# A change to a kernel

A Trainium2 kernel in raw Bass. Each change is traced through the code before it is run; then its result is given, and at the end why.

## The inputs

The reference program's inputs, by name, type and shape:

~~~text
L0_attn_x: float32 [4, 2048, 256]
L0_attn_fwd_in_W: float32 [1024, 256]
L0_attn_fwd_conv_w: float32 [512, 4]
L0_attn_fwd_conv_b: float32 [512]
L0_attn_fwd_xproj_W: float32 [48, 512]
L0_attn_fwd_dt_W: float32 [512, 16]
L0_attn_fwd_dt_b: float32 [512]
L0_attn_fwd_A_log: float32 [512, 16]
L0_attn_fwd_D: float32 [512]
L0_attn_fwd_out_W: float32 [256, 512]
L0_attn_bwd_in_W: float32 [1024, 256]
L0_attn_bwd_conv_w: float32 [512, 4]
L0_attn_bwd_conv_b: float32 [512]
L0_attn_bwd_xproj_W: float32 [48, 512]
L0_attn_bwd_dt_W: float32 [512, 16]
L0_attn_bwd_dt_b: float32 [512]
L0_attn_bwd_A_log: float32 [512, 16]
L0_attn_bwd_D: float32 [512]
L0_attn_bwd_out_W: float32 [256, 512]
L0_attn_proj_W: float32 [256, 512]
L0_attn_proj_b: float32 [256]
L0_ffn_routing_W: float32 [8, 256]
L0_ffn_expert_bias: float32 [8]
L0_ffn_sW1: float32 [256, 128]
L0_ffn_sb1: float32 [128]
L0_ffn_sW2: float32 [128, 256]
L0_ffn_sb2: float32 [256]
L0_ffn_rW1: float32 [8, 256, 128]
L0_ffn_rb1: float32 [8, 128]
L0_ffn_rW2: float32 [8, 128, 256]
L0_ffn_rb2: float32 [8, 256]
~~~

## The kernel

This version passes the check below. Parts that the changes do not touch are left out, as marked.

~~~python
from contextlib import ExitStack
import numpy as np
import concourse.bass as bass
from concourse import mybir
F32 = mybir.dt.float32
ALU = mybir.AluOpType
ACT = mybir.ActivationFunctionType
AX = mybir.AxisListType
BATCH, SEQ, DM = 4, 2048, 256
DI, NST, TAPS, RANK = 512, 16, 4, 16
NEXP, HID = 8, 128
P = 128
T = 512
TB = T // P
NCH = SEQ // T
NCHUNK = BATCH * NCH
NT = DI // P
STEPS = NT * NST
PAIRS = STEPS // 2
MS = NST // 2
EPS = 1e-5
UNIT = 256
EALL = NEXP + 1
XPM = 3 * NST
FW = 4 * DI + NT * TAPS * P
GROUPS = STEPS // 4
RING = 8
P_GROUPS = 2
U_RING = 2
DA_VEC, DA_POOL = 3, 2
SUB = P // 4
def by_pool(s):
    return s % 4 >= 2
VEC_STEPS = [s for s in range(STEPS) if not by_pool(s)]
POOL_STEPS = [s for s in range(STEPS) if by_pool(s)]
VEC_K = {s: k for k, s in enumerate(VEC_STEPS)}
POOL_K = {s: k for k, s in enumerate(POOL_STEPS)}
def table(*entries):
    out = {}
    for slot, name in entries:
        out.setdefault(slot, []).append(name)
    return out
PE_SLOTS = table(
    (0, "x0"), (3, "c0"), (5, "x1"), (8, "c1"), (10, "x2"), (13, "c2"), (15, "x3"), (18, "c3"), (23, "xp"),
    (25, "dt0"), (25, "dt1"), (25, "dt2"), (25, "dt3"), (29, "w0"), (31, "w1"), (33, "w2"), (35, "w3"),
    (37, "z0"), (38, "z1"), (39, "z2"), (40, "z3"))
EMPTIED_BY = {"x": "X", "c": "V", "z": "Z", "d": "L"}
PROJ_PE = {7: 0, 9: 1, 11: 2, 13: 3}
PROJ_ACT = {12: 0, 14: 1, 16: 2, 18: 3}
ACT_SLOTS = table(
    (5, "X0"), (8, "V0"), (10, "X1"), (13, "V1"), (15, "X2"), (18, "V2"), (20, "X3"), (23, "V3"), (24, "SX"),
    (27, "XP"), (31, "L0"), (31, "L1"), (31, "L2"), (31, "L3"), (41, "Z0"), (42, "Z1"), (43, "Z2"), (44, "Z3"),
    (46, "SZ"))
DVE_SLOTS = table((31, "dx0"), (33, "dx1"), (35, "dx2"), (37, "dx3"))
GATE_SLOTS = {5: 3, 21: 0, 37: 1, 53: 2}
GATE_AT = {3: 1, 0: 2, 1: 3, 2: 4}
POOL_SLOTS = table(
    (3, "hs0"), (8, "hl2"), (8, "hs1"), (13, "hl3"), (13, "hs2"), (18, "hs3"), (51, "hl0"), (51, "hl1"))
MOE_PE = table((17, "tr"), (19, "lg"), *[(s, f"up{g}") for g, s in enumerate((21, 24, 27, 30, 32))], (34, "ct"),
               *[(s, f"cb{g}") for g, s in enumerate((44, 46, 48, 50))], *[(53 + k, f"dn{k}") for k in range(5)])
MOE_ACT = table((17, "n0"), (17, "n1"), (22, "xt"), (26, "h0"), (26, "h1"), (29, "h2"), (29, "h3"), (31, "sp"), (32, "h4"), (32, "h5"),
                (35, "h6"), (35, "h7"), (37, "h8"), (39, "ct"), (46, "SH"), (STEPS + 2, "n2"), (STEPS + 2, "n3"))
MOE_DVE = table((9, "b0"), (9, "b1"), (9, "v0"), (9, "v1"), (21, "lg"), (22, "q1"),
                (22, "q2"), (23, "q3"), (24, "q4"), (25, "q5"), (26, "q6"), (28, "q7"),
                *[(s, f"m{g}") for g, s in enumerate((46, 48, 50, 52))], (60, "s2"),
                (60, "b2"), (60, "b3"), (61, "v2"), (61, "v3"))
MOE_POOL = table((3, "a1"), (5, "a2"), (9, "g1"), (9, "e1"), (9, "r1"), (9, "k1"), (31, "p1"), (33, "p2"), (61, "g2"), (61, "e2"), (61, "r2"), (61, "k2"))
def places(slots):
    names = [name for s in sorted(slots) for name in slots[s]]
    return {name: k + 1 for k, name in enumerate(names)}
PE_AT, ACT_AT, DVE_AT, POOL_AT = (places(x) for x in (PE_SLOTS, ACT_SLOTS, DVE_SLOTS, POOL_SLOTS))
MPE_AT, MACT_AT, MDVE_AT, MPOOL_AT = (places(x) for x in (MOE_PE, MOE_ACT, MOE_DVE, MOE_POOL))
def build(nc, a):
    with ExitStack() as ctx:
        def sb(name, shape, dt=F32):
            return ctx.enter_context(nc.sbuf_tensor(name, shape, dt))
        def sem(name):
            return ctx.enter_context(nc.semaphore(name))
# ... lines 79 to 90 left out
        w1 = wbuf[:, :].rearrange("p (k e h) -> p k e h", k=2, e=EALL)
# ... lines 92 to 99 left out
        before = sb("before", [P, 2 * NEXP * NEXP])
# ... lines 101 to 119 left out
        carry = sb("carry", [P, 2, 2])
        stage = sb("stage", [P, 2, DM])
        def bank(name, n=1):
            return ctx.enter_context(nc.psum_tensor(name, [P, n * T], F32))
# ... lines 124 to 127 left out
        fb = bank("fb")
        mb = bank("mb")
        def carve(source, *shapes):
            out, at = [], 0
            for shape in shapes:
                size = int(np.prod(shape))
                letters = "abc"[:len(shape)]
                view = source[:, at:at + size]
                if len(shape) > 1:
                    view = view.rearrange(f"p ({' '.join(letters)}) -> p {' '.join(letters)}",
                                          **{x: n for x, n in zip(letters, shape)})
                out.append(view)
                at += size
            return out
        LARGE = ((2, DM), (2, DM), (2, DM), (2, DM))
        SMALL = ((2, 2, 6), (2, 2, 2), (2, 2), (2, 2), (2, 2), (2, NEXP), (2 * NEXP,), (2 * NEXP,),
# ... lines 144 to 146 left out
            def __init__(self, k, large, hid, small, comb_t, mb):
                self.s_a, self.s_b, self.s_x, self.x1 = large
                self.x1_t = self.s_b
                (self.stats, self.mv, self.veps, self.rstd, self.shift, self.logit, self.soft, self.root,
                 self.cmp_gt, self.cmp_ge, self.rank, self.chosen, self.comb) = small
                self.hid, self.comb_t, self.mb = hid, comb_t, mb
                self.m_pe, self.m_act = sem(f"m_pe{k}"), sem(f"m_act{k}")
                self.m_dve, self.m_pool = sem(f"m_dve{k}"), sem(f"m_pool{k}")
                self.s_mload, self.s_out = sem(f"s_mload{k}"), sem(f"s_out{k}")
# ... lines 156 to 171 left out
        s_gate = sem("s_gate")
        s_proj, s_staged = sem("s_proj"), sem("s_staged")
        s_pe, s_act, s_dve, s_pool = sem("s_pe"), sem("s_act"), sem("s_dve"), sem("s_pool")
        s_xload, s_fw, s_crow = sem("s_xload"), sem("s_fw"), sem("s_crow")
        s_b, s_b_ps = sem("s_b"), sem("s_b_ps")
        s_c = [sem(f"s_c{q}") for q in range(4)]
        s_kept = [sem(f"s_kept{i}") for i in range(NT)]
        s_dt_s = [sem("s_dt_s0"), sem("s_dt_s1")]
        s_dtx_s = [sem("s_dtx_s0"), sem("s_dtx_s1")]
        s_w1, s_w2l = sem("s_w1"), sem("s_w2l")
        s_store = [sem("s_store0"), sem("s_store1")]
        s_passed = sem("s_passed")
        s_w, s_w2, s_w3, s_wt = sem("s_w"), sem("s_w2"), sem("s_w3"), sem("s_wt")
        s_set_pe, s_set_act, s_set_dve, s_set_pool = (sem(f"s_set_{e}") for e in ("pe", "act", "dve", "pool"))
        PER = {id(s_exp): STEPS, id(s_u_vec): len(VEC_STEPS), id(s_u): GROUPS, id(s_scan): STEPS, id(s_mul): GROUPS,
               id(s_sum): GROUPS, id(s_b_ps): GROUPS, id(s_keep): GROUPS, id(s_gate): NT, id(s_proj): NT,
               id(s_staged): NT, id(s_pe): len(PE_AT), id(s_act): len(ACT_AT), id(s_dve): len(DVE_AT),
               id(s_pool): len(POOL_AT), id(s_xload): 16, id(s_fw): 16, id(s_crow): 16, id(s_b): 16,
               id(s_store[0]): 32, id(s_store[1]): 32, id(s_w1): 16, id(s_w2l): 16}
        PER.update({id(x): 16 for x in s_c})
        PER.update({id(x): 32 for x in (*s_kept, *s_dt_s, *s_dtx_s)})
        for x in (set0, set1):
            PER.update({id(x.m_pe): len(MPE_AT), id(x.m_act): len(MACT_AT), id(x.m_dve): len(MDVE_AT),
                        id(x.m_pool): len(MPOOL_AT), id(x.s_mload): 48, id(x.s_out): 16})
        def neighbour(win, off):
            k = 2 * win.j + win.d + off
            if not 2 * NCH <= k < 2 * NCHUNK:
                return None
            return Window(k // 2, k % 2, k // 2 // NCH, k // 2 % NCH)
        class Window:
            def __init__(self, j, d, b=None, c=None, tail=False):
                self.j, self.d, self.b, self.c = j, d, b, c
                self.x = set1 if tail and d else set0
                self.tail = tail
                self.index = 0 if j is None else 2 * j + d
                self.last = (j, d) == (NCHUNK - 1, 1)
                self.after_unit = not (isinstance(b, int) and b == 0)
                if tail:
                    self.number = (c, 1, 1 if d else 2 * NCH * (BATCH - 1) + 1)
                else:
                    self.number = (j, 2, d + 1 - 2 * NCH)
                self.nd = 1 - d
            def at(self, semaphore, place, off=0):
                per = PER[id(semaphore)]
                if self.j is None:
                    return (1 + off) * per + place
                return self.j * (2 * per) + ((self.d + 2 + off) * per + place)
            def unit(self, semaphore, place, off=0):
                per = PER[id(semaphore)]
                counter, step, first = self.number
                return counter * (step * per) + ((first + off) * per + place)
        def settle(eng):
            eng.sem_inc(s_passed, 1)
        block = ctx.enter_context(nc.Block())
        def loops(eng, window, unit):
            for b in range(BATCH):
                for c in range(NCH):
                    for d in range(2):
                        window(Window(b * NCH + c, d, b, c), b > 0)
            unit()
        def tail_units(eng, one):
            for c in range(NCH):
                one([Window(None, d, BATCH, c, tail=True) for d in range(2)])
        @block.sync
        def _(sp):
# ... lines 237 to 252 left out
                              (router_b[:, :, :], "router_b"), (before[:, :], "before")):
                sp.dma_start(dst, a[name]).then_inc(s_w3, 16)
            for q in s_store:
                sp.sem_inc(q, 64)
            for q in (s_b, *s_c, s_xload, s_fw, s_crow):
                sp.sem_inc(q, 16)
            for q in s_kept:
                sp.sem_inc(q, 32)
            for q in (*s_dt_s, *s_dtx_s):
                sp.sem_inc(q, 64)
            for q in (s_w1, s_w2l):
                sp.sem_inc(q, 16)
            for ex in (set0, set1):
                sp.sem_inc(ex.s_out, 16)
                sp.sem_inc(ex.s_mload, 48)
            def put_rows(win):
                sp.wait_ge(s_act, win.at(s_act, ACT_AT["XP"]))
                sp.dma_start(a["bc"][win.nd], rows[0:2 * NST, :]).then_inc(s_crow, 16)
            def load_b(win):
                sp.wait_ge(s_crow, win.at(s_crow, 16))
                sp.wait_ge(s_scan, win.at(s_scan, STEPS, -1))
                src = a["bc"][win.nd, 0:NST, :].rearrange("(k q) t -> k (q t)", k=4)
                sp.dma_start(b_rows[:, win.nd, :, :].rearrange("p q t -> p (q t)"),
                             src.unsqueeze(0).broadcast_to([SUB, 4, 4 * T])).then_inc(s_b, 16)
            def load_c(win, q):
                sp.wait_ge(s_crow, win.at(s_crow, 16))
                sp.wait_ge(s_mul, win.at(s_mul, GROUPS - 4 + q + 1))
                src = a["bc"][win.nd, NST + q:2 * NST:4, :]
                sp.dma_start(c_rows[:, q, :], src.unsqueeze(0).broadcast_to([SUB, 4, T])).then_inc(s_c[q], 16)
            def keep_dt(win, i):
                sp.wait_ge(s_act, win.at(s_act, ACT_AT[f"L{i}"]))
                sp.dma_start(a["dt_d"][win.nd, i], dt[:, i, :]).then_inc(s_kept[i], 16)
            def keep_dtx(win, i):
                sp.wait_ge(s_dve, win.at(s_dve, DVE_AT[f"dx{i}"]))
                sp.dma_start(a["dtx_d"][win.nd, i], dt[:, i, :]).then_inc(s_kept[i], 16)
            def load_spread(win, i, off):
                sp.wait_ge(s_kept[i], win.at(s_kept[i], 32, off - 1))
                used, which = (i - 2, off) if i >= 2 else (i + 2, off - 1)
                sp.wait_ge(s_scan, win.at(s_scan, NST * (used + 1), which))
                e = win.d if off == 0 else win.nd
                for dst, src, loaded in ((dt_s, a["dt_d"], s_dt_s), (dtx_s, a["dtx_d"], s_dtx_s)):
                    v = src[e, i].rearrange("(r c) t -> r (c t)", c=4)
                    sp.dma_start(dst[:, i % 2, :, :].rearrange("p c t -> p (c t)"),
                                 v.unsqueeze(1).broadcast_to([SUB, 4, 4 * T])).then_inc(loaded[i % 2], 16)
            def load_front(win):
                sp.wait_ge(s_pe, win.at(s_pe, PE_AT["z3"]))
                settle(sp)
                if win.j is None:
                    sp.dma_start(x_t[:, :, :], a["x_t"][1]).then_inc(s_xload, 16)
                else:
                    sp.dma_start(x_t[:, :, :], a["x_t"][win.j * 2 + (win.d + 2)]).then_inc(s_xload, 16)
                sp.dma_start(fw[:, :], a["fw"][win.d]).then_inc(s_fw, 16)
            w0 = Window(None, 1)
            put_rows(w0)
            load_b(w0)
            for i in range(NT):
                keep_dt(w0, i)
            for i in range(NT):
                keep_dtx(w0, i)
                if i == 0:
                    load_spread(w0, 0, 1)
            for q in range(4):
                load_c(w0, q)
            load_front(w0)
            sp.wait_ge(s_set_pe, 2 * NT)
            def fetch(win):
                ex = win.x
                row = (win.b * NCH - 1 - win.c) * T + win.d * UNIT
                back = ((win.b - 1) * NCH + win.c + 1) * T + win.d * UNIT
                for dst, src, r in ((ex.s_a, a["part_f"], row), (ex.s_b, a["part_b"], back), (ex.s_x, a["x"], row)):
                    sp.dma_start(dst[:, :, :], src[bass.ds(r, UNIT), :].rearrange("(t p) m -> p t m", t=2)
                                 ).then_inc(ex.s_mload, 16)
            def unit_loads(win):
                ex = win.x
                sp.wait_ge(ex.m_act, win.unit(ex.m_act, MACT_AT["n1"], -1))
                settle(sp)
                sp.wait_ge(ex.m_pe, win.unit(ex.m_pe, MPE_AT["dn4"], -1))
                settle(sp)
                for q in s_store:
                    sp.wait_ge(q, win.at(q, 32, -1))
                settle(sp)
                fetch(win)
                sp.dma_start(wbuf[:, :], a["w1"]).then_inc(s_w1, 16)
            def load_w2(win):
                ex = win.x
                sp.wait_ge(ex.m_pe, win.unit(ex.m_pe, MPE_AT["up4"]))
                settle(sp)
                sp.dma_start(wbuf[:, :], a["w2"]).then_inc(s_w2l, 16)
            def unit_store(win):
                ex = win.x
                sp.wait_ge(ex.m_act, win.unit(ex.m_act, MACT_AT["n3"]))
                settle(sp)
                row = (win.b * NCH - 1 - win.c) * T + win.d * UNIT
                sp.dma_start(a["out"][bass.ds(row, UNIT), :].rearrange("(t p) m -> p t m", t=2),
                             ex.x1[:, :, :]).then_inc(ex.s_out, 16)
            def part_store(win, t):
                dst, row = (a["part_b"], win.j * T) if win.d == 0 else (a["part_f"], win.j * T)
                sp.wait_ge(s_staged, win.at(s_staged, t + 1))
                settle(sp)
                sp.dma_start(dst[bass.ds(row + t * P, P), :], stage[:, t % 2, :]).then_inc(s_store[t % 2], 16)
            def window(win, experts):
                load_spread(win, 1, 0)
                gone, next_one = neighbour(win, -1), neighbour(win, 1)
                if gone:
                    unit_store(gone)
                for t in range(4):
                    part_store(win, t)
                load_spread(win, 2, 0)
                if not win.last:
                    put_rows(win)
                    load_b(win)
                    for i in range(NT):
                        keep_dt(win, i)
                load_spread(win, 3, 0)
                if not win.last:
                    for i in range(NT):
                        keep_dtx(win, i)
                if experts:
                    load_w2(win)
                if not win.last:
                    load_front(win)
                    load_spread(win, 0, 1)
                    for q in range(2):
                        load_c(win, q)
                if next_one:
                    unit_loads(next_one)
                if not win.last:
                    for q in range(2, 4):
                        load_c(win, q)
            def rest_of_it():
                unit_store(neighbour(Window(NCHUNK, 0), -1))
                last = Window(NCHUNK, 0)
                for t in range(4):
                    sp.wait_ge(s_staged, last.at(s_staged, t + 1))
                    sp.dma_start(a["part_b"][NCHUNK * T + t * P:NCHUNK * T + (t + 1) * P, :],
                                 stage[:, t % 2, :]).then_inc(s_store[t % 2], 16)
                for q in s_store:
                    sp.wait_ge(q, last.at(q, 32))
                sp.wait_ge(set0.m_pe, Window(NCHUNK, 0).unit(set0.m_pe, MPE_AT["dn4"], -1))
                sp.wait_ge(s_scan, last.at(s_scan, STEPS, -1))
                sp.dma_start(wbuf[:, :], a["w1"]).then_inc(s_wt, 16)
                sp.dma_start(w2_tail, a["w2"].rearrange("p (e m) -> p e m", e=EALL)).then_inc(s_wt, 16)
                def one(pair):
                    for win in pair:
                        sp.wait_ge(win.x.m_act, win.unit(win.x.m_act, MACT_AT["n1"], -1))
                        settle(sp)
                        sp.wait_ge(win.x.m_pe, win.unit(win.x.m_pe, MPE_AT["up4"], -1))
                        settle(sp)
                        fetch(win)
                    for win in pair:
                        unit_store(win)
# ... lines 404 to 408 left out
        def _(act):
            def front(win, name):
                d, nd = win.d, win.nd
                if name == "SX":
                    act.wait_ge(s_act, win.at(s_act, ACT_AT["V3"]))
                    v = xc[:, nd, :, :].rearrange("p a t -> p (a t)")
                    op = nc.scalar.activation(v, v, ACT.Silu)
                elif name == "SZ":
                    act.wait_ge(s_act, win.at(s_act, ACT_AT["Z3"]))
                    v = zs[:, nd, :, :].rearrange("p a t -> p (a t)")
                    op = nc.scalar.activation(v, v, ACT.Silu)
                elif name == "XP":
                    act.wait_ge(s_pe, win.at(s_pe, PE_AT["xp"]))
                    act.wait_ge(s_crow, win.at(s_crow, 16, -1))
                    op = nc.scalar.copy(rows[0:XPM, :], fb[0:XPM, :])
                else:
                    kind, i = name[0], int(name[1])
                    if kind == "L":
                        act.wait_ge(s_pe, win.at(s_pe, PE_AT[f"dt{i}"]))
                        act.wait_ge(s_kept[i], win.at(s_kept[i], 32, -1))
                        op = nc.scalar.activation(dt[:, i, :], fb[:, :], ACT.Softplus)
                    elif kind == "X":
                        act.wait_ge(s_pe, win.at(s_pe, PE_AT[f"x{i}"]))
                        off = 0 if i >= 2 else -1
                        act.wait_ge(s_pool, win.at(s_pool, POOL_AT[f"hs{(i - 2) % NT}"], off))
                        op = nc.scalar.copy(xi[:, i % 2, 3:3 + T], fb[:, :])
                    elif kind == "V":
                        act.wait_ge(s_pe, win.at(s_pe, PE_AT[f"c{i}"]))
                        op = nc.scalar.activation(xc[:, nd, i, :], fb[:, :], ACT.Identity, bias=conv_b[:, nd, i:i + 1])
                    else:
                        act.wait_ge(s_pe, win.at(s_pe, PE_AT[f"z{i}"]))
                        dst = zs[:, nd, i, :] if nd == 0 else zs[:, nd, i, ::-1]
                        op = nc.scalar.copy(dst, fb[:, :])
                op.then_inc(s_act, 1)
            def stage_out(win, t):
                act.wait_ge(s_proj, win.at(s_proj, t + 1))
                place, off = (32, -1) if t < 2 else (16, 0)
                act.wait_ge(s_store[t % 2], win.at(s_store[t % 2], place, off))
                nc.scalar.copy(stage[:, t % 2, :], mb[:, 0:DM]).then_inc(s_staged, 1)
            def keep(win, g, off):
                act.wait_ge(s_scan, win.at(s_scan, 4 * g + 4, off))
                d = win.d if off == 0 else win.nd
                at = 4 * g % RING
                nc.scalar.activation(state[:, d, 4 * g:4 * g + 4], h[:, at:at + 4, T - 1], ACT.Identity,
                                     scale=carry[:, d, 0:1]).then_inc(s_keep, 1)
            def expert(win, name):
                ex = win.x
                if name[0] == "n":
                    t = int(name[1])
                    act.wait_ge(ex.m_pool, win.unit(ex.m_pool, MPOOL_AT["k1" if t < 2 else "k2"]))
                    if t == 0:
                        act.wait_ge(ex.s_out, win.unit(ex.s_out, 16, -1))
# ... lines 461 to 464 left out
                elif name == "xt":
                    act.wait_ge(ex.m_pe, win.unit(ex.m_pe, MPE_AT["tr"]))
                    op = nc.scalar.copy(ex.x1_t[:, :, :].rearrange("p k t -> p (k t)"), ex.mb[:, :])
                elif name == "sp":
                    act.wait_ge(ex.m_dve, win.unit(ex.m_dve, MDVE_AT["lg"]))
                    act.wait_ge(ex.m_pool, win.unit(ex.m_pool, MPOOL_AT["p1"], -1))
                    op = nc.scalar.activation(ex.soft[:, :], ex.logit[:, :, :].rearrange("p t e -> p (t e)"), ACT.Softplus)
                elif name == "SH":
                    act.wait_ge(ex.m_act, win.unit(ex.m_act, MACT_AT["h8"]))
                    v = ex.hid[:, :, :].rearrange("p e t -> p (e t)")
                    op = nc.scalar.activation(v, v, ACT.Silu)
# ... lines 476 to 484 left out
            def window(win, experts):
                for s in range(STEPS):
                    i = s // NST
                    if s % NST == 0:
                        act.wait_ge(s_dt_s[i % 2], win.at(s_dt_s[i % 2], 16 * (i // 2 + 1)))
                    if s % 4 == 3:
                        g = (s - 7) // 4
                        keep(win, g % (STEPS // 4), 0 if g >= 0 else -1)
                    if by_pool(s):
                        k = POOL_K[s]
                        out = da_pool[k % DA_POOL][:, :]
                        old, off = POOL_STEPS[k - DA_POOL], 0 if k >= DA_POOL else -1
                    else:
                        k = VEC_K[s]
                        out = da_vec[:, (win.index * len(VEC_STEPS) + k) % DA_VEC, :]
                        old, off = VEC_STEPS[k - DA_VEC], 0 if k >= DA_VEC else -1
                    act.wait_ge(s_scan, win.at(s_scan, old + 1, off))
                    nc.scalar.activation(out, dt_s[:, i % 2, s % 4, :], ACT.Exp,
                                         scale=a_neg[:, win.d, s:s + 1]).then_inc(s_exp, 1)
                    if s in PROJ_ACT:
                        stage_out(win, PROJ_ACT[s])
                    names = [x for x in ACT_SLOTS.get(s, ()) if not win.last]
                    for name in names:
                        if name != "SZ":
                            front(win, name)
                    gone = neighbour(win, -1)
                    if gone:
                        for name in MOE_ACT.get(STEPS + s, ()):
                            expert(gone, name)
                    if experts:
                        for name in MOE_ACT.get(s, ()):
                            expert(win, name)
                    if "SZ" in names:
                        front(win, "SZ")
# ... lines 519 to 528 left out
            nc.scalar.mul(av, av, -1.0).then_inc(s_set_act, 1)
            act.wait_ge(s_set_dve, 6)
            w0 = Window(None, 1)
            for s in range(STEPS):
                for name in ACT_SLOTS.get(s, ()):
                    front(w0, name)
                    if name == "Z3":
                        for k in range(2 * NT):
                            act.wait_ge(s_set_pe, k + 1)
                            nc.scalar.copy(out_w[:, k // NT, k % NT, :],
                                           (mb if k % 2 else y)[:, 0:DM]).then_inc(s_set_act, 1)
            def rest_of_it():
                last = Window(NCHUNK, 0)
                for name in ("n2", "n3"):
                    expert(neighbour(last, -1), name)
                for t in range(4):
                    stage_out(last, t)
                def one(pair):
                    for s in sorted(MOE_ACT):
                        for name in MOE_ACT[s]:
                            for win in pair:
                                expert(win, name)
                tail_units(act, one)
            loops(act, window, rest_of_it)
        @block.gpsimd
        def _(pool):
            def front(win, name):
                nd = win.nd
                kind, k = name[:-1], int(name[-1])
                if kind == "hl":
                    nd = win.nd if k >= 2 else win.d
                    pool.wait_ge(s_pe, win.at(s_pe, PE_AT[f"c{(k - 2) % NT}"]))
                    pool.wait_ge(s_pool, win.at(s_pool, POOL_AT[f"hs{(k - 2) % NT}"]))
                    settle(pool)
                    op = nc.gpsimd.tensor_copy(xi[:, k % 2, 0:3], halo[:, nd, k, 0:3])
                else:
                    pool.wait_ge(s_act, win.at(s_act, ACT_AT[f"X{k}"]))
                    pool.wait_ge(s_pool, win.at(s_pool, POOL_AT[f"hl{k}"], 0 if k >= 2 else -1))
                    settle(pool)
                    op = nc.gpsimd.tensor_scalar(halo[:, nd, k, 0:3], xi[:, k % 2, T:T + 3],
                                                 carry[:, nd, 1:2], None, ALU.mult)
                op.then_inc(s_pool, 1)
            def expert(win, name):
# ... lines 572 to 577 left out
                elif name == "a2":
                    pool.wait_ge(ex.m_pool, win.unit(ex.m_pool, MPOOL_AT["a1"]))
                    op = nc.gpsimd.tensor_tensor(ex.s_a[:, :, :].rearrange(flat), ex.s_a[:, :, :].rearrange(flat),
                                                 ex.s_x[:, :, :].rearrange(flat), ALU.add)
# ... lines 582 to 607 left out
            def times_b(win, g, off):
                i, q = divmod(g, 4)
                at = 2 * (g % U_RING)
                if q == 0:
                    pool.wait_ge(s_dtx_s[i % 2], win.at(s_dtx_s[i % 2], 16 * (i // 2 + 1), off))
                if g == 0:
                    pool.wait_ge(s_b, win.at(s_b, 16, off - 1))
                freed = 4 * ((g - U_RING) % GROUPS) + 4
                pool.wait_ge(s_scan, win.at(s_scan, freed, off if g >= U_RING else off - 1))
                e = win.d if off == 0 else win.nd
                nc.gpsimd.tensor_tensor(u_pool[:, at:at + 2, :], dtx_s[:, i % 2, 2:4, :],
                                        b_rows[:, e, q:q + 1, :].broadcast_to([P, 2, T]), ALU.mult).then_inc(s_u, 1)
            def times_c(win, g):
                q = g % 4
                pool.wait_ge(s_scan, win.at(s_scan, 4 * g + 4))
                pool.wait_ge(s_sum, win.at(s_sum, g - P_GROUPS + 1))
                if g < 4:
                    pool.wait_ge(s_c[q], win.at(s_c[q], 16, -1))
                at, to = 4 * g % RING, 4 * (g % P_GROUPS)
                nc.gpsimd.tensor_tensor(p[:, to:to + 4, :], h[:, at:at + 4, :],
                                        c_rows[:, q:q + 1, :].broadcast_to([P, 4, T]), ALU.mult).then_inc(s_mul, 1)
            def window(win, experts):
                for s in range(STEPS):
                    if s % 4 == 3:
                        times_c(win, s // 4)
                        g = s // 4 + 2
                        if g < GROUPS or not win.last:
                            times_b(win, g % GROUPS, g // GROUPS)
                    for name in POOL_SLOTS.get(s, ()):
                        if not win.last:
                            front(win, name)
                    if experts:
                        for name in MOE_POOL.get(s, ()):
                            expert(win, name)
# ... lines 642 to 658 left out
            def rest_of_it():
                pool.wait_ge(s_scan, Window(NCHUNK, 0).at(s_scan, STEPS, -1))
                nc.gpsimd.memset(set1.comb[:, :, :], 1.0).then_inc(s_set_pool, 1)
                def one(pair):
                    for s in sorted(MOE_POOL):
                        for win in pair:
                            for name in MOE_POOL[s]:
                                expert(win, name)
                tail_units(pool, one)
            loops(pool, window, rest_of_it)
        @block.vector
        def _(dve):
            def front(win, name):
                i = int(name[2])
                dve.wait_ge(s_pe, win.at(s_pe, PE_AT[f"w{i}"]))
                dve.wait_ge(s_act, win.at(s_act, ACT_AT[f"L{i}"]))
                dve.wait_ge(s_kept[i], win.at(s_kept[i], 16))
                nc.vector.tensor_tensor(dt[:, i, :], fb[:, :], dt[:, i, :], ALU.mult).then_inc(s_dve, 1)
            def gate(win, i):
                d, off = (win.d, 0) if i < 3 else (win.nd, -1)
                dve.wait_ge(s_sum, win.at(s_sum, 4 * (i + 1), off))
                dve.wait_ge(s_act, win.at(s_act, ACT_AT["SZ"], off - 1))
                zv = zs[:, d, i, :]
                nc.vector.tensor_tensor(zv, y[:, :] if d == 0 else y[:, ::-1], zv, ALU.mult).then_inc(s_gate, 1)
            def expert(win, name):
                ex = win.x
                kind, k = name[0], name[1]
                if kind == "b":
                    t = int(k)
                    if t < 2:
                        dve.wait_ge(ex.m_pool, win.unit(ex.m_pool, MPOOL_AT["a2"]))
                    else:
                        dve.wait_ge(ex.m_dve, win.unit(ex.m_dve, MDVE_AT["s2"]))
                    src = ex.s_a if t < 2 else ex.x1
                    op = nc.vector.bn_stats(ex.stats[:, t // 2, t % 2, :], src[:, t % 2, :])
# ... lines 694 to 698 left out
                elif name == "lg":
                    dve.wait_ge(ex.m_pe, win.unit(ex.m_pe, MPE_AT["lg"]))
                    op = nc.vector.tensor_tensor(ex.logit[:, :, :], ex.mb[:, 0:2 * NEXP].rearrange("p (t e) -> p t e", t=2),
                                                 router_b[:, :, :], ALU.add)
                elif kind == "q":
# ... lines 704 to 707 left out
                    if name in ("q1", "q2"):
                        dve.wait_ge(ex.m_dve, win.unit(ex.m_dve, MDVE_AT["lg"]))
                        out, cmp = (ex.cmp_gt, ALU.is_gt) if name == "q1" else (ex.cmp_ge, ALU.is_ge)
                        op = nc.vector.tensor_tensor(out[:, :, :, :], other, own, cmp)
# ... lines 712 to 735 left out
            def times_b(win, s):
                i, q = s // NST, s % NST // 4
                if s % NST == 0:
                    dve.wait_ge(s_dtx_s[i % 2], win.at(s_dtx_s[i % 2], 16 * (i // 2 + 1)))
                if s % 4 == 0:
                    dve.wait_ge(s_b_ps, win.at(s_b_ps, s // 4 + 1))
                k = VEC_K[s]
                dve.wait_ge(s_scan, win.at(s_scan, VEC_STEPS[k - 1] + 1, 0 if k else -1))
                nc.vector.tensor_tensor(u_vec[:, :], b_ps[s // 4 % 2][:, :], dtx_s[:, i % 2, s % 4, :],
                                        ALU.mult).then_inc(s_u_vec, 1)
# ... lines 746 to 762 left out
            def window(win, experts):
                c = win.c
                nc.vector.tensor_copy(carry[:, win.d, 0:1], carry_tab[:, bass.ds(c, 1)])
                nc.vector.tensor_copy(carry[:, win.nd, 1:2], carry_tab[:, bass.ds(c + win.d, 1)])
                for s in range(STEPS):
                    if not by_pool(s):
                        times_b(win, s)
                    scan(win, s)
                    if s in GATE_SLOTS:
                        gate(win, GATE_SLOTS[s])
                    for name in DVE_SLOTS.get(s, ()):
                        if not win.last:
                            front(win, name)
                    if experts:
                        for name in MOE_DVE.get(s, ()):
                            expert(win, name)
# ... lines 779 to 799 left out
            def rest_of_it():
                gate(Window(NCHUNK, 0), 3)
                def one(pair):
                    for s in sorted(MOE_DVE):
                        for win in pair:
                            for name in MOE_DVE[s]:
                                expert(win, name)
                tail_units(dve, one)
            loops(dve, window, rest_of_it)
        @block.tensor
        def _(pe):
            order = [n for s in sorted(PE_SLOTS) for n in PE_SLOTS[s]]
            def free_fb(win, name):
                k = order.index(name)
                last = order[k - 1]
                if last[0] == "w":
                    pe.wait_ge(s_dve, win.at(s_dve, DVE_AT[f"dx{last[1]}"], 0 if k else -1))
                else:
                    emptied = "XP" if last == "xp" else EMPTIED_BY[last[0]] + last[-1]
                    pe.wait_ge(s_act, win.at(s_act, ACT_AT[emptied], 0 if k else -1))
            def front(win, name):
                nd = win.nd
                free_fb(win, name)
                if name[:2] == "dt":
                    i = int(name[2])
                    mm = nc.tensor.matmul(fb[:, :], dt_w[:, nd, i * P:(i + 1) * P], rows[32:32 + RANK + 1, :],
                                          start=True, stop=True)
                elif name[0] == "w":
                    mm = nc.tensor.matmul(fb[:, :], ident[:, :], xc[:, nd, int(name[1]), :], start=True, stop=True)
                elif name == "xp":
                    pe.wait_ge(s_act, win.at(s_act, ACT_AT["SX"]))
                    for k in range(NT):
                        mm = nc.tensor.matmul(fb[0:XPM, :], xp_w[:, nd, k, :], xc[:, nd, k, :],
                                              start=(k == 0), stop=(k == NT - 1))
                elif name[0] == "c":
                    i = int(name[1])
                    pe.wait_ge(s_act, win.at(s_act, ACT_AT[f"X{i}"]))
                    pe.wait_ge(s_pool, win.at(s_pool, POOL_AT[f"hl{i}"], 0 if i >= 2 else -1))
                    for k in range(TAPS):
                        mm = nc.tensor.matmul(fb[:, :], conv_d[:, i, k, :], xi[:, i % 2, k:k + T],
                                              start=(k == 0), stop=(k == TAPS - 1))
                else:
                    i = int(name[1])
                    if name == "x0":
                        pe.wait_ge(s_xload, win.at(s_xload, 16))
                        pe.wait_ge(s_fw, win.at(s_fw, 16))
                    col = i * P + (DI if name[0] == "z" else 0)
                    for k in range(2):
                        mm = nc.tensor.matmul(fb[:, :], in_w[:, k, col:col + P], x_t[:, k, :],
                                              start=(k == 0), stop=(k == 1))
                mm.then_inc(s_pe, 1)
            def project(win, t):
                pd = win.nd
                pe.wait_ge(s_staged, win.at(s_staged, t))
                if t == 0:
                    if win.after_unit:
                        pe.wait_ge(set0.m_dve, win.unit(set0.m_dve, MDVE_AT["s2"], -1))
                    pe.wait_ge(s_gate, win.at(s_gate, GATE_AT[3]))
                if pd == 0:
                    nc.tensor.matmul(mb[:, 0:DM], ones, proj_b, start=True, stop=False)
                for k in range(NT):
                    mm = nc.tensor.matmul(mb[:, 0:DM], zs[:, pd, k, t * P:(t + 1) * P], out_w[:, pd, k, :],
                                          start=(k == 0 and pd == 1), stop=(k == NT - 1))
                mm.then_inc(s_proj, 1)
            def expert(win, name):
# ... lines 865 to 899 left out
                elif name[:2] == "cb":
                    g = int(name[2])
                    if g == 0:
                        pe.wait_ge(ex.m_act, win.unit(ex.m_act, MACT_AT["ct"]))
                    else:
                        pe.wait_ge(ex.m_dve, win.unit(ex.m_dve, MDVE_AT[f"m{g - 1}"]))
# ... lines 906 to 924 left out
                mm.then_inc(ex.m_pe, 1)
            def b_to_psum(win, g, off):
                if g == 0:
                    pe.wait_ge(s_b, win.at(s_b, 16, off - 1))
                pe.wait_ge(s_u_vec, win.at(s_u_vec, 2 * ((g - 2) % GROUPS) + 2, off if g >= 2 else off - 1))
                e = win.d if off == 0 else win.nd
                nc.tensor.matmul(b_ps[g % 2][:, :], ident[:, :], b_rows[:, e, g % 4, :],
                                 start=True, stop=True).then_inc(s_b_ps, 1)
            def add_up(win, g, off):
                i, q = divmod(g, 4)
                d = win.d if off == 0 else win.nd
                if q == 0:
                    pe.wait_ge(s_gate, win.at(s_gate, GATE_AT[(i - 1) % NT], off))
                    nc.tensor.matmul(y[:, :], skip_d[:, d, i, :], xc[:, d, i, :], start=True, stop=False)
                pe.wait_ge(s_mul, win.at(s_mul, g + 1, off))
                for c in range(4):
                    mm = nc.tensor.matmul(y[SUB * c:SUB * (c + 1), :], fold[:, :], p[:, 4 * (g % P_GROUPS) + c, :],
                                          start=False, stop=(q == 3))
                mm.then_inc(s_sum, 1)
            def window(win, experts):
                for s in range(STEPS):
                    if s % 4 == 0:
                        g = s // 4 - 2
                        add_up(win, g % GROUPS, 0 if g >= 0 else -1)
                        if s // 4 + 1 < GROUPS or not win.last:
                            b_to_psum(win, (s // 4 + 1) % GROUPS, (s // 4 + 1) // GROUPS)
                    if s in PROJ_PE:
                        project(win, PROJ_PE[s])
                    for name in PE_SLOTS.get(s, ()):
                        if not win.last:
                            front(win, name)
                    if experts:
                        for name in MOE_PE.get(s, ()):
                            expert(win, name)
# ... lines 959 to 967 left out
            of = b_rows[:, 1, :, :].rearrange("p n t -> p (n t)").rearrange("p (d k c) -> p d k c", d=2, k=2)
            pf = da_vec[:, 0:2, :].rearrange("p a t -> p (a t)").rearrange("p (k m) -> p k m", k=4)
            w0 = Window(None, 1)
            for s in range(STEPS):
                for name in PE_SLOTS.get(s, ()):
                    front(w0, name)
                    if name == "z3":
                        for k in range(2 * NT):
                            d, i = divmod(k, NT)
                            if k >= 2:
                                pe.wait_ge(s_set_act, 2 + k - 1)
                            for m in range(2):
                                mm = nc.tensor.matmul((mb if k % 2 else y)[:, 0:DM], of[:, d, m, i * P:(i + 1) * P],
# ... lines 981 to 989 left out
            def rest_of_it():
# ... lines 991 to 993 left out
                for t in range(4):
                    project(last, t)
                pe.wait_ge(s_staged, last.at(s_staged, NT))
                pe.wait_ge(s_set_pool, 4)
                def one(pair):
                    for s in sorted(MOE_PE):
                        for name in MOE_PE[s]:
                            for win in pair:
                                expert(win, name)
                tail_units(pe, one)
            loops(pe, window, rest_of_it)
def kernel(**inputs):
# ... lines 1006 to 1008 left out
    L = {k[3:]: v for k, v in g.items()}
# ... lines 1010 to 1019 left out
    xp = [np.concatenate([m[RANK + by_four], m[RANK + NST + by_four], m[:RANK]], 0).T for m in both("xproj_W")]
    dtw = [np.concatenate([w.T, b[None]], 0) for w, b in zip(both("dt_W"), both("dt_b"))]
    w1 = np.concatenate([L["ffn_rW1"], L["ffn_sW1"][None]], 0)
    lower = np.tile((np.arange(NEXP)[None] < np.arange(NEXP)[:, None]).astype(np.float32).reshape(1, -1), (P, 2))
    carry = np.ones((P, NCH + 1), np.float32)
# ... lines 1025 to 1039 left out
    arrays = {
# ... lines 1041 to 1059 left out
        "router_b": np.tile(L["ffn_expert_bias"][None, None], (P, 2, 1)),
# ... lines 1061 to 1064 left out
    a = {k: nc.dram_tensor(f"in_{k}", v.shape, mybir.dt.from_np(v.dtype), kind="ExternalInput").ap()
         for k, v in arrays.items()}
    a["part_f"] = nc.dram_tensor("part_f", (NCHUNK * T, DM), F32, kind="Internal").ap()
    a["part_b"] = nc.dram_tensor("part_b", ((NCHUNK + 1) * T, DM), F32, kind="Internal").ap()
    a["bc"] = nc.dram_tensor("bc", (2, 2 * NST, T), F32, kind="Internal").ap()
    a["dt_d"] = nc.dram_tensor("dt_d", (2, NT, P, T), F32, kind="Internal").ap()
    a["dtx_d"] = nc.dram_tensor("dtx_d", (2, NT, P, T), F32, kind="Internal").ap()
    a["out"] = nc.dram_tensor("out", (BATCH * SEQ, DM), F32, kind="ExternalOutput").ap()
# ... lines 1073 to 1076 left out
~~~

## The check

Each version is built for the chip and then run in the instruction-level simulator with its race detector on. The run must end, and the outputs must be finite and agree with the reference within bounds. A version can fail by a data race, a semaphore race, a deadlock, NaN or inf, wrong values, a read of memory that it has not written, or a refusal by the build. The simulator fills memory that was never written with NaN and refuses most reads of bytes that still belong to an earlier tile. The race detector takes semaphore waits and drains, with what follows from them, as order. Queue order serves between TensorE's matmuls and transposes, except in the row-tile case below; on another engine it does not order a compute instruction's write after an earlier compute instruction's read, whatever the distance. It also counts as data races, when nothing orders them, two engines on one PSUM bank and 32-partition quadrant, reads included; two matmuls from different row tiles of one tiling mode into one bank and quadrant; and two Pool instructions in which different Q7 cores both read or both write the same 16 partitions, the cores being counted from each operand's start partition. A wait on an engine's compute instruction covers its earlier compute instructions. Most reads of SBUF or PSUM bytes last written under another tensor's name are refused, padding included.

## Change 1, to the kernel above

~~~diff
--- before.py
+++ after.py
@@ -41,30 +41,32 @@
         out.setdefault(slot, []).append(name)
     return out
 PE_SLOTS = table(
-    (0, "x0"), (3, "c0"), (5, "x1"), (8, "c1"), (10, "x2"), (13, "c2"), (15, "x3"), (18, "c3"), (23, "xp"),
-    (25, "dt0"), (25, "dt1"), (25, "dt2"), (25, "dt3"), (29, "w0"), (31, "w1"), (33, "w2"), (35, "w3"),
-    (37, "z0"), (38, "z1"), (39, "z2"), (40, "z3"))
-EMPTIED_BY = {"x": "X", "c": "V", "z": "Z", "d": "L"}
-PROJ_PE = {7: 0, 9: 1, 11: 2, 13: 3}
-PROJ_ACT = {12: 0, 14: 1, 16: 2, 18: 3}
+    (0, "x0"), (3, "c0"), (5, "x1"), (7, "c1"), (9, "x2"), (11, "c2"), (13, "x3"), (15, "c3"), (17, "z0"), (18, "z1"),
+    (20, "xp"), (24, "dt0"), (25, "dt1"), (28, "dt2"), (29, "dt3"), (32, "z2"), (33, "z3"),
+    (36, "w0"), (40, "w1"), (41, "w2"), (44, "w3"))
+EMPTIED_BY = {"x": "X", "c": "V", "z": "Z", "d": "D"}
+PROJ_PE = {8: 0, 10: 1, 12: 2, 14: 3}
+PROJ_ACT = {11: 0, 13: 1, 15: 2, 17: 3}
 ACT_SLOTS = table(
-    (5, "X0"), (8, "V0"), (10, "X1"), (13, "V1"), (15, "X2"), (18, "V2"), (20, "X3"), (23, "V3"), (24, "SX"),
-    (27, "XP"), (31, "L0"), (31, "L1"), (31, "L2"), (31, "L3"), (41, "Z0"), (42, "Z1"), (43, "Z2"), (44, "Z3"),
+    (3, "X0"), (6, "V0"), (8, "X1"), (10, "V1"), (12, "X2"), (14, "V2"), (16, "X3"), (18, "V3"), (19, "Z0"), (20, "Z1"),
+    (20, "SX"), (24, "XP"), (27, "D0"), (28, "D1"), (31, "D2"), (32, "D3"), (33, "SP"), (34, "Z2"), (36, "Z3"),
     (46, "SZ"))
-DVE_SLOTS = table((31, "dx0"), (33, "dx1"), (35, "dx2"), (37, "dx3"))
+DVE_SLOTS = table((37, "dx0"), (41, "dx1"), (43, "dx2"), (45, "dx3"))
 GATE_SLOTS = {5: 3, 21: 0, 37: 1, 53: 2}
 GATE_AT = {3: 1, 0: 2, 1: 3, 2: 4}
 POOL_SLOTS = table(
-    (3, "hs0"), (8, "hl2"), (8, "hs1"), (13, "hl3"), (13, "hs2"), (18, "hs3"), (51, "hl0"), (51, "hl1"))
-MOE_PE = table((17, "tr"), (19, "lg"), *[(s, f"up{g}") for g, s in enumerate((21, 24, 27, 30, 32))], (34, "ct"),
-               *[(s, f"cb{g}") for g, s in enumerate((44, 46, 48, 50))], *[(53 + k, f"dn{k}") for k in range(5)])
-MOE_ACT = table((17, "n0"), (17, "n1"), (22, "xt"), (26, "h0"), (26, "h1"), (29, "h2"), (29, "h3"), (31, "sp"), (32, "h4"), (32, "h5"),
-                (35, "h6"), (35, "h7"), (37, "h8"), (39, "ct"), (46, "SH"), (STEPS + 2, "n2"), (STEPS + 2, "n3"))
+    (3, "hs0"), (7, "hl2"), (7, "hs1"), (11, "hl3"), (11, "hs2"), (15, "hs3"), (51, "hl0"), (51, "hl1"))
+MOE_PE = table((16, "tr"), (20, "lg"), *[(s, f"up{g}") for g, s in enumerate((21, 24, 28, 32, 36))], (40, "ct"),
+               *[(s, f"cb{g}") for g, s in enumerate((44, 48, 49, 52))],
+               *[(s, f"dn{k}") for k, s in enumerate((53, 54, 56, 57, 58))])
+MOE_ACT = table((17, "n0"), (17, "n1"), (20, "xt"), (26, "h0"), (26, "h1"), (29, "h2"), (29, "h3"), (32, "h4"), (32, "h5"),
+                (33, "sp"), (35, "h6"), (35, "h7"), (38, "h8"), (43, "ct"), (46, "SH"), (STEPS + 2, "n2"), (STEPS + 2, "n3"))
 MOE_DVE = table((9, "b0"), (9, "b1"), (9, "v0"), (9, "v1"), (21, "lg"), (22, "q1"),
                 (22, "q2"), (23, "q3"), (24, "q4"), (25, "q5"), (26, "q6"), (28, "q7"),
-                *[(s, f"m{g}") for g, s in enumerate((46, 48, 50, 52))], (60, "s2"),
+                *[(s, f"m{g}") for g, s in enumerate((47, 49, 51, 53))], (60, "s2"),
                 (60, "b2"), (60, "b3"), (61, "v2"), (61, "v3"))
-MOE_POOL = table((3, "a1"), (5, "a2"), (9, "g1"), (9, "e1"), (9, "r1"), (9, "k1"), (31, "p1"), (33, "p2"), (61, "g2"), (61, "e2"), (61, "r2"), (61, "k2"))
+MOE_POOL = table((3, "a1"), (5, "a2"), (9, "g1"), (9, "e1"), (9, "r1"), (9, "k1"), (33, "p1"), (33, "p2"),
+                 (61, "g2"), (61, "e2"), (61, "r2"), (61, "k2"))
 def places(slots):
     names = [name for s in sorted(slots) for name in slots[s]]
     return {name: k + 1 for k, name in enumerate(names)}
@@ -175,7 +177,7 @@
         s_xload, s_fw, s_crow = sem("s_xload"), sem("s_fw"), sem("s_crow")
         s_b, s_b_ps = sem("s_b"), sem("s_b_ps")
         s_c = [sem(f"s_c{q}") for q in range(4)]
-        s_kept = [sem(f"s_kept{i}") for i in range(NT)]
+        s_kept_dt, s_kept = sem("s_kept_dt"), [sem(f"s_kept{i}") for i in range(NT)]
         s_dt_s = [sem("s_dt_s0"), sem("s_dt_s1")]
         s_dtx_s = [sem("s_dtx_s0"), sem("s_dtx_s1")]
         s_w1, s_w2l = sem("s_w1"), sem("s_w2l")
@@ -188,8 +190,8 @@
                id(s_staged): NT, id(s_pe): len(PE_AT), id(s_act): len(ACT_AT), id(s_dve): len(DVE_AT),
                id(s_pool): len(POOL_AT), id(s_xload): 16, id(s_fw): 16, id(s_crow): 16, id(s_b): 16,
                id(s_store[0]): 32, id(s_store[1]): 32, id(s_w1): 16, id(s_w2l): 16}
-        PER.update({id(x): 16 for x in s_c})
-        PER.update({id(x): 32 for x in (*s_kept, *s_dt_s, *s_dtx_s)})
+        PER.update({id(x): 16 for x in (*s_c, s_kept_dt, *s_kept)})
+        PER.update({id(x): 32 for x in (*s_dt_s, *s_dtx_s)})
         for x in (set0, set1):
             PER.update({id(x.m_pe): len(MPE_AT), id(x.m_act): len(MACT_AT), id(x.m_dve): len(MDVE_AT),
                         id(x.m_pool): len(MPOOL_AT), id(x.s_mload): 48, id(x.s_out): 16})
@@ -256,8 +258,8 @@
                 sp.sem_inc(q, 64)
             for q in (s_b, *s_c, s_xload, s_fw, s_crow):
                 sp.sem_inc(q, 16)
-            for q in s_kept:
-                sp.sem_inc(q, 32)
+            for q in (s_kept_dt, *s_kept):
+                sp.sem_inc(q, 16)
             for q in (*s_dt_s, *s_dtx_s):
                 sp.sem_inc(q, 64)
             for q in (s_w1, s_w2l):
@@ -279,14 +281,15 @@
                 sp.wait_ge(s_mul, win.at(s_mul, GROUPS - 4 + q + 1))
                 src = a["bc"][win.nd, NST + q:2 * NST:4, :]
                 sp.dma_start(c_rows[:, q, :], src.unsqueeze(0).broadcast_to([SUB, 4, T])).then_inc(s_c[q], 16)
-            def keep_dt(win, i):
-                sp.wait_ge(s_act, win.at(s_act, ACT_AT[f"L{i}"]))
-                sp.dma_start(a["dt_d"][win.nd, i], dt[:, i, :]).then_inc(s_kept[i], 16)
+            def keep_dt(win):
+                sp.wait_ge(s_act, win.at(s_act, ACT_AT["SP"]))
+                sp.dma_start(a["dt_d"][win.nd].rearrange("i p t -> p i t"), dt[:, :, :]).then_inc(s_kept_dt, 16)
             def keep_dtx(win, i):
                 sp.wait_ge(s_dve, win.at(s_dve, DVE_AT[f"dx{i}"]))
                 sp.dma_start(a["dtx_d"][win.nd, i], dt[:, i, :]).then_inc(s_kept[i], 16)
             def load_spread(win, i, off):
-                sp.wait_ge(s_kept[i], win.at(s_kept[i], 32, off - 1))
+                sp.wait_ge(s_kept_dt, win.at(s_kept_dt, 16, off - 1))
+                sp.wait_ge(s_kept[i], win.at(s_kept[i], 16, off - 1))
                 used, which = (i - 2, off) if i >= 2 else (i + 2, off - 1)
                 sp.wait_ge(s_scan, win.at(s_scan, NST * (used + 1), which))
                 e = win.d if off == 0 else win.nd
@@ -305,8 +308,7 @@
             w0 = Window(None, 1)
             put_rows(w0)
             load_b(w0)
-            for i in range(NT):
-                keep_dt(w0, i)
+            keep_dt(w0)
             for i in range(NT):
                 keep_dtx(w0, i)
                 if i == 0:
@@ -361,16 +363,16 @@
                 if not win.last:
                     put_rows(win)
                     load_b(win)
-                    for i in range(NT):
-                        keep_dt(win, i)
+                    keep_dt(win)
                 load_spread(win, 3, 0)
                 if not win.last:
-                    for i in range(NT):
-                        keep_dtx(win, i)
+                    load_front(win)
+                    keep_dtx(win, 0)
                 if experts:
                     load_w2(win)
                 if not win.last:
-                    load_front(win)
+                    for i in range(1, NT):
+                        keep_dtx(win, i)
                     load_spread(win, 0, 1)
                     for q in range(2):
                         load_c(win, q)
@@ -417,16 +419,20 @@
                     act.wait_ge(s_act, win.at(s_act, ACT_AT["Z3"]))
                     v = zs[:, nd, :, :].rearrange("p a t -> p (a t)")
                     op = nc.scalar.activation(v, v, ACT.Silu)
+                elif name == "SP":
+                    act.wait_ge(s_act, win.at(s_act, ACT_AT["D3"]))
+                    v = dt[:, :, :].rearrange("p a t -> p (a t)")
+                    op = nc.scalar.activation(v, v, ACT.Softplus)
                 elif name == "XP":
                     act.wait_ge(s_pe, win.at(s_pe, PE_AT["xp"]))
                     act.wait_ge(s_crow, win.at(s_crow, 16, -1))
                     op = nc.scalar.copy(rows[0:XPM, :], fb[0:XPM, :])
                 else:
                     kind, i = name[0], int(name[1])
-                    if kind == "L":
+                    if kind == "D":
                         act.wait_ge(s_pe, win.at(s_pe, PE_AT[f"dt{i}"]))
-                        act.wait_ge(s_kept[i], win.at(s_kept[i], 32, -1))
-                        op = nc.scalar.activation(dt[:, i, :], fb[:, :], ACT.Softplus)
+                        act.wait_ge(s_kept[i], win.at(s_kept[i], 16, -1))
+                        op = nc.scalar.copy(dt[:, i, :], fb[:, :])
                     elif kind == "X":
                         act.wait_ge(s_pe, win.at(s_pe, PE_AT[f"x{i}"]))
                         off = 0 if i >= 2 else -1
@@ -532,7 +538,7 @@
             for s in range(STEPS):
                 for name in ACT_SLOTS.get(s, ()):
                     front(w0, name)
-                    if name == "Z3":
+                    if name == "SZ":
                         for k in range(2 * NT):
                             act.wait_ge(s_set_pe, k + 1)
                             nc.scalar.copy(out_w[:, k // NT, k % NT, :],
@@ -671,8 +677,8 @@
             def front(win, name):
                 i = int(name[2])
                 dve.wait_ge(s_pe, win.at(s_pe, PE_AT[f"w{i}"]))
-                dve.wait_ge(s_act, win.at(s_act, ACT_AT[f"L{i}"]))
-                dve.wait_ge(s_kept[i], win.at(s_kept[i], 16))
+                dve.wait_ge(s_act, win.at(s_act, ACT_AT["SP"]))
+                dve.wait_ge(s_kept_dt, win.at(s_kept_dt, 16))
                 nc.vector.tensor_tensor(dt[:, i, :], fb[:, :], dt[:, i, :], ALU.mult).then_inc(s_dve, 1)
             def gate(win, i):
                 d, off = (win.d, 0) if i < 3 else (win.nd, -1)
@@ -944,10 +950,10 @@
             def window(win, experts):
                 for s in range(STEPS):
                     if s % 4 == 0:
+                        if s // 4 + 1 < GROUPS or not win.last:
+                            b_to_psum(win, (s // 4 + 1) % GROUPS, (s // 4 + 1) // GROUPS)
                         g = s // 4 - 2
                         add_up(win, g % GROUPS, 0 if g >= 0 else -1)
-                        if s // 4 + 1 < GROUPS or not win.last:
-                            b_to_psum(win, (s // 4 + 1) % GROUPS, (s // 4 + 1) // GROUPS)
                     if s in PROJ_PE:
                         project(win, PROJ_PE[s])
                     for name in PE_SLOTS.get(s, ()):
@@ -971,7 +977,7 @@
             for s in range(STEPS):
                 for name in PE_SLOTS.get(s, ()):
                     front(w0, name)
-                    if name == "z3":
+                    if name == "w3":
                         for k in range(2 * NT):
                             d, i = divmod(k, NT)
                             if k >= 2:
~~~

### Trace

1. Hunks in order.
- Slot tables: PE, ACT, DVE, POOL and the four MOE tables get new places. `L` becomes `D`, a new ACT item `SP` appears, `w3` replaces `z3` as last in PE order, and `sp` moves behind `h5`.
- `s_kept_dt` is added. `s_kept[i]` goes from 32 to 16 per window, and its initial increment likewise.
- sync: one `keep_dt` DMA for all of `dt`; `load_spread` gets two waits; `load_front` moves ahead of the `keep_dtx` calls.
- ACT: `SP` softplus in place over `dt`; `D` is a copy from `fb`; the set-up copies follow `SZ`.
- DVE: `dx` waits on `SP` and `s_kept_dt`.
- PE: `b_to_psum` goes before `add_up`; the set-up matmuls follow `w3`.

2. Order on bank `fb`. PE: x0 c0 x1 c1 x2 c2 x3 c3 z0 z1 xp dt0-3 z2 z3 w0-3. ACT emptying: X0 V0 X1 V1 X2 V2 X3 V3 Z0 Z1 (SX) XP D0-3 (SP) Z2 Z3. The sequences match. `free_fb` for dt1 finds "dt0", `EMPTIED_BY["d"] + "0"` = "D0", which exists. w0 waits Z3; w1-w3 wait dx0-dx2. For x0, `order[-1]` is w3, so the wait is on `s_dve`, `dx3`, off -1. No overlap on the bank.

3. Does that x0 wait start in the prologue? For `w0`, `at` gives (1-1)*4+4 = 4. The sync prologue waits for dx0 at 4+1 = 5 with only four DVE increments to come, reaching 8 for dx3, so `s_dve` must start at 4. The initialising line is left out, but the baseline numbering needs it. `s_act` per window grows from 19 to 20. `PER` takes `len(ACT_AT)`; the initial increment is left out.

4. Semaphore numbers. `s_kept_dt` starts at 16; `keep_dt(w0)` brings 32. `load_spread(w0, 0, 1)` waits (1+0)*16+16 = 32. Window j=0,d=0, off 0 waits 0+(2-1)*16+16 = 32, and its own store ends at 48, which is what `dx` waits for. j=1,d=0: 32+32+16 = 80 after the store, 64 before. `s_kept[i]` has the same numbers. D_i in `w0` waits 16, the initial value. Consistent.

5. Can a later DMA fill an earlier wait? The Trainium skill's DMA page warns of two DMAs in flight on one semaphore. The next `keep_dt` waits on SP, after D_i, which waited `s_kept[i]` of the previous window, which follows `dx`, which waited the old `s_kept_dt`. Only one is ever in flight. Closed by `act.wait_ge(s_kept[i], win.at(s_kept[i], 16, -1))`.

6. Memory of `dt`. D_i writes after the old dtx store is complete. SP waits D3 on its own engine. The store waits SP; dx waits the full store before overwriting. DRAM `dt_d[nd]` was read by the spreads of the window before; ACT waited their `s_dt_s` at steps 16, 32, 48, before this SP. The view "i p t -> p i t" has shape [128, 4, 512], equal to `dt`, with partitions in dim 0. Legal.

7. `zs` is now written at ACT slot 19 rather than 41. Do `project` reads of `zs[:, nd]` still run? They sit at PE slots 8, 10, 12, 14; Z0 waits PE z0 at slot 17, behind them. gate 3 (DVE slot 5) writes `zs[:, nd, 3]`, and project 0 waits `GATE_AT[3]`, so Z writes follow it too. Closed. SZ at 46 precedes the next window's gates, which wait for it.

8. `load_front` overwrites `x_t` and `fw` after z3. The only fronts after z3 are w0-w3, reading `ident` and `xc`; conv and input matmuls are all earlier. Safe.
`xc`: V0 waits c0, behind the skip matmul of group 12 (PE slot 56) and the old w matmuls. `rows`: XP waits the xp matmul, behind the old dt matmuls, and the `s_crow` store. Safe.

9. Swap of `b_to_psum` and `add_up`. At s=24 `b_to_psum(7)` needs u of steps 20 and 21. Step 21 needs scan 20; with the ring of 8 that leans on products of group 3, which need `s_sum` 2, from PE slot 12. `add_up(4)` at 24 needs gate 0, on DVE slot 21, after `times_b(21)`; that gate needs group 3, PE slot 20. No cycle. At s=0, group 15 of the previous window's u needs nothing of add_up(14). At s=60, the last window skips only group 0 of the next.

10. Engine stalls. ACT at slot a needs scans up to about a-4, hence PE up to about a-8; PE at a multiple of four p needs u of step p-3, hence ACT exp to p-4. New pairs: x1 at 5 waits V0 at 6; z0 at 17 waits V3 at 18; dt1 at 25 waits D0 at 27; dt3 at 29 waits D2 at 31; w0 at 36 waits Z3 at 36; w2 at 41 waits dx1 at 41; w3 at 44 waits dx2 at 43. All lie within the slack. Pool hs1 at 7 waits X1 at ACT 8, after `times_c(1)` and `times_b(3)` are issued; hs2 at 11 waits X2 at 12, hs3 at 15 waits X3 at 16. Fine. cb1 at 48 waits m0 at 47, cb2 at 49 waits m1 at 49, cb3 at 52 waits m2 at 51; scan 49 needs b group 12, PE slot 44.

11. sync queue: keep_dt waits ACT 33; load_spread(3,0) feeds Pool slot 43 and ACT 48; load_front waits PE 33; keep_dtx0 waits DVE 37; load_w2 waits up4 at PE 36; keep_dtx 1-3 wait DVE 41-45. None needs a DMA queued behind it; part_store precedes them, and stage_out 2 at ACT 15 gets its slot from part_store 0.

12. `mb`: tr moves to PE 16, and stage_out 3 sits at ACT 17 before n0 and n1, where it used to come after n1 at 18. The waits of `tr` are left out; if it waits n1, the staging read is now covered even by that, a stronger order. PE 16 waiting on ACT 17 needs only PE 14 and earlier. lg at 20 follows xp; xt at ACT 20 follows SX. `sp` after `h5` waits only DVE lg; p1 and p2 both at Pool 33 wait ACT 33, whose D3 needs PE 29. In the tail, p1 and p2 now run per window, with nothing returning to the other window in the printed lines.

13. Prologue. PE needs dx0-dx2 for w1-w3; these need SP, keep_dt and load_b, none behind the set-up copies in the printed lines. The old order had z0 behind dx3 as well, so the chain is the same. ACT copies follow SZ, PE matmuls follow w3: both are last in their lists, so neither engine waits across the other's. `of` lies in `b_rows[:, 1]`, while load_b(w0) writes index 0. `load_b(window 0)` writes index 1 only after PE xp. Closed.

14. Weighing: no printed line leaves an access unordered or a cycle. The riskiest new accesses are the early Z0 write, closed by PE order behind project 3, and the in-place SP, closed by the D3 wait and `s_kept_dt`. Left-out expert waits and initial increments carry the remaining doubt. The forecast is a pass.

Verdict before the run: it passes the check (chance of passing: 86 in 100).

### Result

The version passed the check. It also gave the right result on a Trainium2 chip.

## Why change 1 passed

A near version failed with a data race:

~~~text
RaceCondition: Single-core race (core 0)
READ(carry) without proper synchronization with prior op WRITE(carry) which is DVE instruction #13, but this READ is only synchronized with DVE instructions through #11.
Prior Instruction I-15796 : DVE TensorCopy out=[dt.float32@carry_set+3:[[4, 128], [1, 1]]] in=[dt.float32@carry_tab_set:[[5, 128], [1, 1]]] 
[cut]
~~~

From that version to this one:

~~~diff
--- before.py
+++ after.py
@@ -56,5 +56,5 @@
 GATE_AT = {3: 1, 0: 2, 1: 3, 2: 4}
 POOL_SLOTS = table(
-    (1, "hs0"), (5, "hl2"), (5, "hs1"), (9, "hl3"), (9, "hs2"), (13, "hs3"), (51, "hl0"), (51, "hl1"))
+    (3, "hs0"), (7, "hl2"), (7, "hs1"), (11, "hl3"), (11, "hs2"), (15, "hs3"), (51, "hl0"), (51, "hl1"))
 MOE_PE = table((16, "tr"), (20, "lg"), *[(s, f"up{g}") for g, s in enumerate((21, 24, 28, 32, 36))], (40, "ct"),
                *[(s, f"cb{g}") for g, s in enumerate((44, 48, 49, 52))],
~~~

The easiest place to break was a read that the diff only re-times. `hs` reads `carry[:, nd, 1:2]` on Pool. DVE rewrites those bytes at the head of every window with `nc.vector.tensor_copy(carry[:, win.nd, 1:2], ...)`, an instruction that increments nothing. The waits inside `hs`, on `X{k}` and `hl{k}`, name no DVE instruction.

What keeps it right is slot 3. Pool's `window` calls `times_c(win, s // 4)` before the `POOL_SLOTS` loop. `times_c(win, 0)` waits `s_scan` for `win.at(s_scan, 4)`, a scan of the same window that DVE issues after the copies. The check's rule decides: a wait on an engine's compute instruction covers its earlier compute instructions.

The near version had `(1, "hs0")`. Slot 1 comes before this window's first `times_c`, so the read was ordered only through DVE #11, while the write was #13. The message's `carry_set+3` is `carry[:, 1, 1]`, the second copy of a window with `d` = 0. The message does not name the reader; likely it is `hs0`, the only `hs` ahead of slot 3 there. The kernel before the change also had `(3, "hs0")`. The chip run agrees with the pass.

The trace in hindsight. The forecast was right. One step has a false clause: step 12 says that `sp` "waits only DVE lg", but the printed `sp` also waits `ex.m_pool` for `p1` with offset -1. That is the unit before on the same set, so no stall follows from it. The real risk was missed, however: no step mentions `carry`. Step 10 came nearest, placing hs1 at slot 7 "after `times_c(1)` and `times_b(3)` are issued", but used this only for stalls and did not look at hs0 in slot 3. Step 6 lists the waits at "steps 16, 32, 48" and leaves out step 0, where `s % NST == 0` also holds. The recounted semaphore values (32, 48, 80) and the growth from 19 to 20 agree with the code. Step 3 inferred a left-out initial increment, and step 12 guessed at the waits of `tr`; the pass settles in the simulator that neither breaks this version.

To carry over. When a schedule table moves an instruction to an earlier slot, list every operand it reads, small per-window scalars included, and find the wait that orders each one's writer. That wait may stand in a neighbouring call on the same queue, as `times_c` does at slot 3.
